# A change to a kernel

A Trainium2 kernel in raw Bass. Each change is traced through the code before it is run; then its result is given, and at the end why.

## The inputs

From the reference program:

~~~python
kernel_name = 'mk_adj_resnorm_d4_adj_r2_b1cbf4'
~~~

The reference program's inputs, by name, type and shape:

~~~text
x: float32 [8, 1024, 128]
adj: float32 [1024, 1024]
L0_gnn_W: float32 [128, 128]
L0_gnn_b_lin: float32 [128]
L0_gnn_b: float32 [128]
L1_gnn_W1: float32 [256, 128]
L1_gnn_b1: float32 [256]
L1_gnn_g1: float32 [256]
L1_gnn_be1: float32 [256]
L1_gnn_W2: float32 [128, 256]
L1_gnn_b2: float32 [128]
L1_gnn_g2: float32 [128]
L1_gnn_be2: float32 [128]
L2_gnn_W: float32 [3, 128, 128]
L2_gnn_bias: float32 [128]
L3_gnn_W: float32 [128, 128]
L3_gnn_a: float32 [256, 1]
~~~

## The kernel

This version passes the check below. Parts that the changes do not touch are left out, as marked.

~~~python
from contextlib import ExitStack
import concourse.bass as bass
from concourse import mybir
P = 128
EPS = 1e-5
DOWN = 2.0 ** -30
BIG = 1e30
NCONST = 7
CLAMP = 1e20
ARENA = 85
WS = P + 4
F32, F32R, BF16 = mybir.dt.float32, mybir.dt.float32r, mybir.dt.bfloat16
ALU, ACT = mybir.AluOpType, mybir.ActivationFunctionType
EQ = ALU.is_equal
class Batch:
    def __init__(self, b, n, p, count):
        self.b, self.n, self.p = b, n, p
        known = isinstance(b, int)
        self.prev = not known or 1 <= b <= count
        self.before_prev = not known or 2 <= b <= count + 1
        self.cur = not known or 0 <= b < count
        self.nxt = not known or b < count - 1
        self.index = b if known else None
        self.after_next = not known or b < count - 2
def before(eng, count, body):
    body(Batch(-1, -1, 1, count))
def batches(eng, count, body):
    body(Batch(0, 0, 0, count))
    later_batches(eng, count, body)
def later_batches(eng, count, body, last=1):
    with eng.Fori(0, (count - 1 - last) // 2) as i:
        body(Batch(i * 2 + 1, i, 1, count))
        body(Batch(i * 2 + 2, i + 1, 0, count))
    for b in range(count - last, count):
        body(Batch(b, b // 2, b % 2, count))
def middle_batches(eng, count, body):
    body(Batch(1, 0, 1, count))
    with eng.Fori(0, (count - 4) // 2) as i:
        body(Batch(i * 2 + 2, i + 1, 0, count))
        body(Batch(i * 2 + 3, i + 1, 1, count))
    for b in range(count - 2, count):
        body(Batch(b, b // 2, b % 2, count))
def after(eng, count, body):
    body(Batch(count, count // 2, 0, count))
def for_batches(eng, count, body):
    before(eng, count, body)
    batches(eng, count, body)
    after(eng, count, body)
def graph_layers(nc, a, out):
    B, N, C = a["x"].shape
    NT = N // P
    HT = NT // 2
    HN = N // 2
    HB = a["w1t"].shape[1] // P
    assert C == P and NT == 8 and HB == 2 and B % 2 == 0
    with ExitStack() as ctx:
        def sb(name, shape, dt=F32):
            return ctx.enter_context(nc.sbuf_tensor(name, shape, dt))
        def sem(name):
            return ctx.enter_context(nc.semaphore(name))
        X = sb("X", [P, B, NT, C])
        AT = sb("AT", [P, NT, N], F32R)
        agHL = sb("agHL", [P, 2, N], F32R)
        G = sb("G", [P, NT, N], BF16)
# ... lines 65 to 95 left out
        with nc.sbuf_tensor("spare", [P, 4, N], F32) as spare:
            pass
        with nc.sbuf_tensor("FR", [P, 2, 2, N], F32R) as FR, nc.sbuf_tensor("arena", [P, ARENA * 256], F32) as arena:
            pass
        H = sb("H", [P, 4, NT, HN], F32R)
        sb("H_rest", [P, (ARENA - 48) * 256])
        def region(kb, size_kb):
            return arena[:, int(kb * 256):int((kb + size_kb) * 256)]
# ... lines 104 to 111 left out
        def attention_regions(xT_kb, hN_kb, width, T_kb, U_kb, PT_kb, PT_step, OT_kb, Y_kb):
            return (region(xT_kb, 4), region(hN_kb, width / 16).rearrange("p (q t c) -> p q t c", q=2, c=width),
                    region(T_kb, 16).rearrange("p (q n) -> p q n", q=4), region(U_kb, 8).rearrange("p (q n) -> p q n", q=2),
                    region(PT_kb, 2 * PT_step).rearrange("p (q n) -> p q n", q=2)[:, :, 0:NT * HN].rearrange(
                        "p q (m n) -> p q m n", m=NT),
                    region(OT_kb, 4).rearrange("p (q n) -> p q n", q=2),
                    region(Y_kb, 4).rearrange("p (q t c) -> p q t c", q=2, c=C))
        REG = {0: attention_regions(8, 12, C, 20, 36, 44, 16, 76, 80), 3: attention_regions(56, 60, WS, 68.25, 16, 0, 24, 40, 44)}
        scol = REG[3][1][:, :, :, C:WS]
        SJ = [dinvb[:], spare[:, 0]]
# ... lines 122 to 124 left out
        DU = agHL[:, 0].rearrange("p (t n) -> p t n", t=NT)
# ... lines 126 to 133 left out
        def ps(name, shape):
            return ctx.enter_context(nc.psum_tensor(name, shape, F32))
# ... lines 136 to 151 left out
        (zn_ok, c_ps, c_y, c_bn, c_mv, c_l, c_ln, c_step, c_nw, c_x, c_xa, t_ps, t_ok, xb_ok, h_ps, h_hi, h_r, h_lo,
         rb_ok) = (sem(n) for n in ("zn_ok c_ps c_y c_bn c_mv c_l c_ln c_step c_nw c_x c_xa t_ps t_ok xb_ok h_ps h_hi "
                                    "h_r h_lo rb_ok").split())
        dc_ok, a_ps, a_y, a_bn, a_mv, a_l, a_ln, a_step, a_nw, e_x, e_x4 = (
            sem(n) for n in "dc_ok a_ps a_y a_bn a_mv a_l a_ln a_step a_nw e_x e_x4".split())
        def att_semaphores(tag, own):
            names = ("zero_done w_done exp_done tr_done pt_done pv_done ot_done back_done bn_done lnexp_done newt_done "
                     "norm_done hn_ps hn_ok nm_ok rs_ok mv_ok l_ok newt_step y0_ok").split() + own.split()
            sems = {n: sem(f"{tag}_{n}") for n in names}
            sems["x_in"] = [sem(f"{tag}_x_in{i}") for i in range(2)]
            return sems
        A0 = att_semaphores("l0", "scores_done ht_ps hi_ok lo_ok")
        A3 = att_semaphores("l3", "leak_done xt_ps xt_ok u_ok sb_ps sj_ok res_ok norm_act norm_dve fin_back "
                            "fin_y fin_bn fin_mv fin_l fin_ln fin_step fin_nw")
        A3["out_ok"] = [sem(f"l3_out_ok{i}") for i in range(2)]
        block = ctx.enter_context(nc.Block())
        def v4(t):
            return t.rearrange("p (t c) -> p t c", c=C)
        def xrow(b, t):
            return X2[:, bass.ds(b * N + t * C, C)]
        def zrow(h, b, c0, n):
            return Z1f[:, bass.ds(b * N + ((1 - h) * 48 * 256 + c0), n)]
        def slot(b):
            return region(48 + 4 * b, 4)
        def h_bank(t):
            return psS[t % 4 // 2][:, t % 2 * HN:(t % 2 + 1) * HN]
        def a_bank(i):
            return psS[1][:, i % 2 * HN:(i % 2 + 1) * HN]
        def last_norm(eng, op, q, r, sem_x):
            for t in {4: (0, 1), 5: (2, 3), 6: (4, 5), 7: (6, 7)}.get(r, ()):
                i = q * NT + t
                if t == 0:
                    eng.wait_ge(a_nw, 2)
                    alone(eng)
                n = op(X[:, 4 + q, t, :], rstdg[:, 1, i:i + 1], nbiasg[:, 1, i:i + 1])
                if t == NT - 1:
                    n.then_inc(sem_x, 1)
        def xall(b):
            return X2[:, bass.ds(b * N, N)]
        def parts(k):
            return FR[:, B % 2] if k.index == B else agHL
        def alone(eng):
            eng.sem_inc(gate, 1)
        CAST_AT = 6
        BACK_AT, Y_AT, LN_EXP_AT, REFINE_AT, NORM_AT = (1, 5), (2, 6), (3, 6), (5, 7), (5, 7)
        def first_pe(pe):
            A = A0
            xT, hN, T, U, PT, OT, Y = REG[0]
            def scores(q, r, s):
                hi, lo = FR[:, q, 0], FR[:, q, 1]
                cs = slice(r * P, (r + 1) * P)
                for ch in range(2):
                    o = psS[r % 2][:, ch * HN:(ch + 1) * HN]
                    cc = slice(ch * HN, (ch + 1) * HN)
                    nc.tensor.matmul(o, hi[:, cs], hi[:, cc], start=True, stop=False)
                    nc.tensor.matmul(o, hi[:, cs], lo[:, cc], start=False, stop=False)
                    mm = nc.tensor.matmul(o, lo[:, cs], hi[:, cc], start=False, stop=True)
                mm.then_inc(A["scores_done"], 1)
            def body(k):
                b, p = k.b, k.p
                for r in range(NT):
                    s = b * NT + r
                    if k.index == B and r == 1:
# ... lines 215 to 218 left out
                        tr.then_inc(db_ps, 1)
                    if k.cur if r < NT - 1 else k.nxt:
                        if r == NT - 1:
                            pe.wait_ge(A["lo_ok"], b * 2 + 4)
                        if k.prev or (k.cur and r >= 1):
                            pe.wait_ge(A["w_done"], s)
                        if r < NT - 1:
                            scores(p, r + 1, s + 1)
                        else:
                            scores(1 - p, 0, s + 1)
                    if k.prev and r == 0 or k.cur and r >= 1:
# ... lines 230 to 239 left out
                    if (k.prev and r <= 4) or (k.cur and r >= 5):
                        j = (r - 1) % 4
                        if j == 0:
# ... lines 243 to 246 left out
                            if r == 5:
                                pe.wait_ge(A["hn_ok"], b * 2 + 2)
                        q = p if r >= 5 else 1 - p
                        hq = (((r - 1) // 4) - 1) % 2
                        for m in (2 * j, 2 * j + 1):
# ... lines 252 to 255 left out
                    if r in BACK_AT and k.prev:
# ... lines 257 to 263 left out
                        elif k.nxt:
                            pe.wait_ge(h32_ok, b * 2 + 4)
                        else:
                            pe.wait_ge(A["y0_ok"], half_no)
                        for t in range(HT):
# ... lines 269 to 273 left out
                    if r in (3, 4):
                        if k.index == -1:
                            pe.wait_ge(w0_ok, 2)
                        if r == 3:
                            pe.wait_ge(A["x_in"][1 - p], (k.n + (1 if p else 0)) * 16 + 16)
                            if k.prev:
                                pe.wait_ge(A["y0_ok"], b * 2 - 1)
                            elif k.cur:
                                pe.wait_ge(A["hn_ok"], b * 2 + 2)
                        else:
                            pe.wait_ge(h32_ok, b * 2 + 3)
                        nc.tensor.matmul(psB[:], w0[:], xtS[:, 1 - p, (r - 3) * HN:(r - 2) * HN],
                                         start=True, stop=True).then_inc(A["ht_ps"], 1)
                    if r in (6, 7):
                        pe.wait_ge(h32_ok, b * 2 + 4)
# ... lines 289 to 297 left out
        def first_act(act):
            A = A0
            xT, hN, T, U, PT, OT, Y = REG[0]
            def aux(b, p, r, cur):
                if r in (3, 4):
                    if cur is False and r == 3:
                        act.wait_ge(w0_ok, 2)
                    act.wait_ge(A["ht_ps"], b * 2 + r)
                    nc.scalar.activation(FR[:, 1 - p, 0, (r - 3) * HN:(r - 2) * HN], psB[:], ACT.Identity,
                                         bias=blin).then_inc(A["hi_ok"], 1)
                    if cur is False and r == 3:
                        act.wait_ge(bsum_ok, 1)
                    nc.scalar.activation(xT[:, (r - 3) * HN:(r - 2) * HN], psB[:], ACT.Identity,
# ... lines 311 to 315 left out
            def ln_exp(b, r):
                h = LN_EXP_AT.index(r)
                half_no = b * 2 - 2 + h
                act.wait_ge(A["mv_ok"], half_no + 1)
                nc.scalar.activation(newt[:, h, 0, 0:HT], mv[:, h, 0:HT, 1], ACT.Ln,
                                     bias=epsc[:]).then_inc(A["l_ok"], 1)
                act.wait_ge(A["l_ok"], half_no + 1)
                nc.scalar.activation(newt[:, h, 1, 0:HT], newt[:, h, 0, 0:HT], ACT.Exp,
                                     scale=-0.5).then_inc(A["lnexp_done"], 1)
            def mask_rows(t):
                act.wait_ge(g_in[t // 2], 16)
                if t == 0:
                    act.wait_ge(setup_ok, 3)
                nc.scalar.activation(G[:, t, :], X[:, t].rearrange("p t c -> p (t c)"), ACT.Identity, bias=one[:],
                                     scale=-1.0, accum_out=deg[:, 0, t:t + 1]).then_inc(g_cast, 1)
            def adj_t_rows(t):
                nc.scalar.activation(AT2[:, bass.ds(t * N, N)], xall(t), ACT.Copy,
                                     accum_out=deg[:, 1, bass.ds(t, 1)]).then_inc(at_cast, 1)
            def body(k):
                b, p = k.b, k.p
                for r in range(NT):
# ... lines 337 to 339 left out
                    if r == 0 and k.cur and k.prev:
                        aux(b - 1, 1 - p, NT - 1, True)
                    if k.index == -1 and r >= HT:
                        mask_rows(r - HT)
# ... lines 344 to 359 left out
                    if k.prev and r in (0, 4):
                        h = 1 if r else 0
                        half_no = b * 2 - 2 + h
                        act.wait_ge(A["pv_done"], half_no + 1)
# ... lines 364 to 386 left out
                    if k.index == -1 and r == NT - 1:
                        aux(b, p, NT - 1, False)
                    if k.index == B and r == 0:
                        act.wait_ge(dinv_ok, 1)
# ... lines 391 to 395 left out
        def first_dve(dve):
            A = A0
# ... lines 398 to 451 left out
        def half_rows(dve, A, Y, b, h):
            alone(dve)
            for t in range(HT):
                y = nc.vector.scalar_tensor_tensor(Y[:, h, t, :], psB[:, t * P:(t + 1) * P],
                                                   rsum[:, h * HT + t:h * HT + t + 1], xrow(b, h * HT + t),
                                                   ALU.mult, ALU.add)
            y.then_inc(A["y0_ok"], 1)
            dve.wait_ge(A["y0_ok"], b * 2 + h + 1)
        def half_stats(dve, A, Y, half_no, h):
            for t in range(HT):
                nc.vector.bn_stats(stats[:, h, t, :], Y[:, h, t, :]).then_inc(A["bn_done"], 1)
            dve.wait_ge(A["bn_done"], half_no * HT + HT)
            alone(dve)
            for t in range(HT):
                m = nc.vector.bn_aggr(mv[:, h, t, :], stats[:, h, t, :])
            m.then_inc(A["mv_ok"], 1)
        def half_refine(dve, A, half_no, h):
            dve.wait_ge(A["lnexp_done"], half_no + 1)
            refine(dve, mv[:, h, 0:HT, 1], mv[:, h, 0:HT, 0], newt[:, h, :, 0:HT], rstd[:, h, 0:HT],
                   nbias[:, h, 0:HT], A["newt_step"], half_no, A["newt_done"])
        def pair_bank(last, i):
            if last and i in (1, 2):
                return psS[0][:, (i - 1) * HN:(i - 1) * HN + 2 * P]
            return psO[:, i % 2 * 2 * P:(i % 2 + 1) * 2 * P]
        def last_pe(pe):
            A = A3
            xT, hN, T, U, PT, OT, Y = REG[3]
            def back(b, h):
                for t in range(HT):
                    tr = nc.tensor.transpose(psB[:, t * P:(t + 1) * P], OT[:, h, t * P:(t + 1) * P], ident[:])
                tr.then_inc(A["back_done"], 1)
            def values_and_scores(tiles):
                for j, t in enumerate(tiles):
                    mm = nc.tensor.matmul(psB[:, j * WS:(j + 1) * WS], xT[:, t * P:(t + 1) * P], w3a[:],
                                          start=True, stop=True)
                mm.then_inc(A["hn_ps"], 1)
            def body(k, steps=range(NT)):
                b, p = k.b, k.p
                for r in steps:
# ... lines 491 to 502 left out
                    if k.prev and r == 0:
# ... lines 504 to 506 left out
                        elif k.cur:
                            pe.wait_ge(A["hn_ok"], b * 3 + 3)
                        else:
                            pe.wait_ge(A["y0_ok"], b * 2 - 2)
                        back(b - 1, 0)
                    if k.nxt and r == 1:
                        if k.prev:
                            pe.wait_ge(A["y0_ok"], b * 2 - 1)
                        else:
                            pe.wait_ge(A["xt_ok"], b * 2 + 3)
                        x_back(1 - p, 1)
                    if k.nxt and r == 2:
# ... lines 519 to 523 left out
                        for q in range(2):
                            mm = nc.tensor.matmul(psS[1 - p][:, q * HN:(q + 1) * HN], w_all, xT[:, q * HN:(q + 1) * HN],
                                                  start=True, stop=True)
                        mm.then_inc(A["sb_ps"], 1)
                    if k.prev and r == 4:
                        pe.wait_ge(A["ot_done"], b * 4)
                        if k.nxt:
                            pe.wait_ge(A["hn_ok"], b * 3 + 4)
                        else:
                            pe.wait_ge(A["y0_ok"], b * 2 - 1)
                        back(b - 1, 1)
                    if k.nxt and r in (3, 5, 6):
# ... lines 536 to 538 left out
                        elif n == 1 and k.prev:
                            pe.wait_ge(A["y0_ok"], b * 2)
                        else:
                            pe.wait_ge(A["hn_ok"], b * 3 + 3 + n)
                        values_and_scores(range(3 * n, min(3 * n + 3, NT)))
# ... lines 544 to 547 left out
                    if k.cur and r >= 3 or k.prev and r <= 2:
                        u = (r - 3) % NT
                        pair, part = u // 2, u % 2
                        bb, q = (b, p) if r >= 3 else (b - 1, 1 - p)
                        last = k.index == B or k.index == B - 1 and r >= 3
                        o = pair_bank(last, pair)
# ... lines 554 to 569 left out
            def x_back(q, half):
                for t in range(HT):
                    tr = nc.tensor.transpose(psB[:, t * P:(t + 1) * P], xs[:, q, half * HT + t, :], ident[:])
                tr.then_inc(A["xt_ps"], 1)
            return body, x_back
        def last_act(act):
            A = A3
            xT, hN, T, U, PT, OT, Y = REG[3]
            def exponential(b, p, r):
                act.wait_ge(A["w_done"], b * NT + r + 1)
                alone(act)
                i = p * NT + r
                nc.scalar.activation(T[:, r % 4, :], T[:, r % 4, :], ACT.Exp, bias=negmax[:, i:i + 1], scale=-1.0,
                                     accum_out=sums[:, i:i + 1]).then_inc(A["exp_done"], 1)
            def rows(b, h):
                act.wait_ge(A["back_done"], b * 2 + 1 + h)
                act.wait_ge(A["rs_ok"], b * 2 + 1 + h)
                act.wait_ge(A["out_ok"][h], b * 16 + 16)
                alone(act)
                for t in range(HT):
                    y = nc.scalar.activation(Y[:, h, t, :], psB[:, t * P:(t + 1) * P], ACT.Copy,
                                             scale=rsum[:, h * HT + t:h * HT + t + 1])
                y.then_inc(A["y0_ok"], 1)
            def ln_exp(half_no, h):
                act.wait_ge(A["mv_ok"], half_no + 1)
                nc.scalar.activation(newt[:, h, 0, 0:HT], mv[:, h, 0:HT, 1], ACT.Ln,
                                     bias=epsc[:]).then_inc(A["l_ok"], 1)
                act.wait_ge(A["l_ok"], half_no + 1)
                nc.scalar.activation(newt[:, h, 1, 0:HT], newt[:, h, 0, 0:HT], ACT.Exp,
                                     scale=-0.5).then_inc(A["lnexp_done"], 1)
            def pair(b, i, last):
                act.wait_ge(A["pv_done"], b * 4 + i + 1)
                nc.scalar.copy(OT[:, i // 2, i % 2 * 2 * P:(i % 2 + 1) * 2 * P],
                               pair_bank(last, i)).then_inc(A["ot_done"], 1)
            def values(b, q, n):
                t0, t1 = 3 * n, min(3 * n + 3, NT)
                act.wait_ge(A["hn_ps"], b * 3 + 4 + n)
                nc.scalar.copy(hN[:, q, t0:t1, :],
                               psB[:, 0:(t1 - t0) * WS].rearrange("p (t c) -> p t c", c=WS)).then_inc(A["hn_ok"], 1)
            def body(k, steps=range(NT), with_exp=True):
                b, p = k.b, k.p
                for r in steps:
# ... lines 612 to 641 left out
            def x_turned(count, half):
                act.wait_ge(A["xt_ps"], count)
                nc.scalar.copy(xT[:, half * HN:(half + 1) * HN], psB[:]).then_inc(A["xt_ok"], 1)
            return body, exponential, x_turned
        def last_dve(dve):
            A = A3
            xT, hN, T, U, PT, OT, Y = REG[3]
            def body(k, steps=range(NT)):
                b, p = k.b, k.p
                for r in steps:
# ... lines 652 to 661 left out
                    if k.cur and r >= 1 or k.prev and r == 0:
                        q, rl = (p, r - 1) if r else (1 - p, NT - 1)
                        dve.wait_ge(A["leak_done"], s)
                        alone(dve)
# ... lines 666 to 684 left out
        def degrees(dve):
            for t in range(NT):
                nc.vector.tensor_tensor_reduce(diag_tmp[:, t, :], G[:, t, t * P:(t + 1) * P], ident[:], 1.0, 0.0,
                                               ALU.mult, ALU.add, deg[:, 2, t:t + 1]).then_inc(diag_ok, 1)
            dve.wait_ge(diag_ok, NT)
            dve.wait_ge(at_cast, NT)
            nc.vector.tensor_scalar(dcol[:], deg[:, 2, :], -1.0, 1.0, ALU.mult, ALU.add).then_inc(dc_ok, 1)
            nc.vector.scalar_tensor_tensor(deg[:, 3, :], deg[:, 2, :], float(N), deg[:, 1, :], ALU.add,
                                           ALU.add).then_inc(dg_ok, 1)
            dve.wait_ge(dg_ok, 1)
            nc.vector.tensor_tensor(deg[:, 3, :], deg[:, 3, :], deg[:, 0, :], ALU.subtract).then_inc(dg_ok, 1)
        def scaled_hi(act, b, p):
            act.wait_ge(A0["norm_done"], b * 2 + 2)
            alone(act)
            for t in range(NT):
                h = nc.scalar.activation(FR[:, p, 0, t * P:(t + 1) * P], xrow(b, t), ACT.Copy, scale=dinv[:, t:t + 1])
            h.then_inc(ahi_ok, 1)
        def scaled_lo(dve, b, p):
            dve.wait_ge(ahi_ok, b + 1)
            alone(dve)
            for t in range(NT):
                lo = nc.vector.scalar_tensor_tensor(FR[:, p, 1, t * P:(t + 1) * P], xrow(b, t), dinv[:, t:t + 1],
                                                    FR[:, p, 0, t * P:(t + 1) * P].bitcast(F32), ALU.mult,
                                                    ALU.subtract)
            lo.then_inc(alo_ok, 1)
        def refine(dve, var, mean, tmp, y_out, nb_out, step, turn, done, eps=EPS):
            y0, q, f = tmp[:, 1], tmp[:, 2], tmp[:, 3]
            nc.vector.tensor_tensor(q, y0, y0, ALU.mult).then_inc(step, 1)
            dve.wait_ge(step, turn * 4 + 1)
            nc.vector.scalar_tensor_tensor(f, var, eps, q, ALU.add, ALU.mult).then_inc(step, 1)
            dve.wait_ge(step, turn * 4 + 2)
            nc.vector.tensor_scalar(q, f, -0.5, 1.5, ALU.mult, ALU.add).then_inc(step, 1)
            dve.wait_ge(step, turn * 4 + 3)
            nc.vector.tensor_tensor(y_out, y0, q, ALU.mult).then_inc(step, 1)
            dve.wait_ge(step, turn * 4 + 4)
            nc.vector.scalar_tensor_tensor(nb_out, mean, -1.0, y_out, ALU.mult, ALU.mult).then_inc(done, 1)
        @block.sync
        def _(sp):
# ... lines 723 to 728 left out
            for i in range(4):
                sp.dma_start(stage[:, 2 * i:2 * i + 2, :], adj_v[:, 2 * i:2 * i + 2, :]).then_inc(g_in[i], 16)
            for dst, name in ((w3, "w3"), (w3t[:], "w3t"), (w1t[:], "w1t"), (acol[:], "acol")):
                sp.dma_start(dst, a[name]).then_inc(consts_in, 16)
            sp.dma_start(w2t[:], a["w2t"].rearrange("(h p) o -> p h o", p=P)).then_inc(consts_in, 16)
            sp.dma_start(wl2[:], a["wl2"].rearrange("k p o -> p k o")).then_inc(consts_in, 16)
            sp.dma_start(bias2[:], a["bias2"].broadcast_to([P, C])).then_inc(consts_in, 16)
            sp.dma_start(xtS[:, 1], xtin[:, N:2 * N]).then_inc(A0["x_in"][1], 16)
            for i in range(4):
                sp.wait_ge(g_cast, 2 * i + 2)
                sp.dma_start(stage[:, 2 * i:2 * i + 2, :], adjt_v[:, 2 * i:2 * i + 2, :]).then_inc(at_in[i], 16)
            def l0(k):
                if k.nxt and k.index not in (-1, 0):
                    sp.wait_ge(A0["ht_ps"], k.b * 2)
                    sp.dma_start(xtS[:, 1 - k.p], xtin[:, bass.ds((k.b + 1) * N, N)]).then_inc(
                        A0["x_in"][1 - k.p], 16)
                if k.cur:
                    sp.wait_ge(at_cast, k.b + 1)
                    alone(sp)
                    if k.index != 0:
                        sp.wait_ge(xr_in, k.b * 16)
                    sp.dma_start(v4(xall(k.b)), xin[:, bass.ds(k.b * NT, NT), :]).then_inc(xr_in, 16)
            for_batches(sp, B, l0)
            def l3_load(b, q):
                sp.dma_start(xs[:, q].rearrange("p t c -> p (t c)"), xall(b)).then_inc(A3["x_in"][q], 16)
            def l3(k, load):
                if load:
                    if k.index is None:
                        sp.wait_ge(e_x4, 4)
                    else:
                        sp.wait_ge(e_x, 3) if k.index == 0 else sp.wait_ge(e_x4, 4)
                    sp.wait_ge(A3["xt_ps"], k.b * 2 + 2)
                    alone(sp)
                    l3_load(k.b + 2, k.p)
                if k.prev:
                    for h in range(2):
                        sp.wait_ge(A3["norm_done"], k.b * 2 - 1 + h)
                        alone(sp)
                        sp.dma_start(outv[:, bass.ds((k.b - 1) * NT + h * HT, HT), :], REG[3][6][:, h]).then_inc(
                            A3["out_ok"][h], 16)
            for b in range(2):
                sp.wait_ge(e_x, b + 1)
                l3_load(b, b)
            l3(Batch(0, 0, 0, B), True)
            with sp.Fori(0, (B - 4) // 2) as i:
                l3(Batch(i * 2 + 1, i, 1, B), True)
                l3(Batch(i * 2 + 2, i + 1, 0, B), True)
            for b in range(B - 3, B):
                l3(Batch(b, b // 2, b % 2, B), b < B - 2)
            sp.wait_ge(A3["norm_done"], 2 * B - 1)
            sp.dma_start(outv[:, (B - 1) * NT:(B - 1) * NT + HT, :], REG[3][6][:, 0]).then_inc(A3["out_ok"][0], 16)
            for i in range(2):
                sp.wait_ge(A3["norm_act"], i + 1)
                sp.wait_ge(A3["norm_dve"], i + 1)
                t0 = (B - 1) * NT + HT + 2 * i
                sp.dma_start(outv[:, t0:t0 + 2, :], REG[3][6][:, 1, 2 * i:2 * i + 2]).then_inc(A3["out_ok"][1], 16)
            for h in range(2):
                sp.wait_ge(A3["out_ok"][h], 16 * (B + 1 + h))
        @block.gpsimd
        def _(pool):
            U = REG[0][3]
            nc.gpsimd.memset(U[:, 0, 0:P], 1.0).then_inc(setup_ok, 1)
            nc.gpsimd.memset(epsc[:], EPS).then_inc(setup_ok, 1)
            nc.gpsimd.memset(one[:], 1.0).then_inc(setup_ok, 1)
            pool.wait_ge(setup_ok, 1)
            nc.gpsimd.affine_select(out=ident[:], in_=U[:, 0, 0:P], compare_op=EQ, fill=0.0, base=0,
                                    pattern=[[-1, P]], channel_multiplier=1).then_inc(ident_ok, 1)
            pool.wait_ge(ident_ok, 1)
            def a_plus_i(t):
                pool.wait_ge(at_cast, t + 1)
                dblk = AT[:, t, t * P:(t + 1) * P]
                nc.gpsimd.tensor_tensor(dblk, dblk.bitcast(F32), ident[:], ALU.add).then_inc(tri_ok, 1)
            def l0(k):
                for r in range(NT):
                    i = k.p * NT + r
                    if k.index == 0 and r == 1:
                        pool.wait_ge(consts_in, 16 * NCONST)
                        nc.gpsimd.tensor_copy(w1HL[:, 0, :], w1t[:]).then_inc(w1_ok, 1)
                        pool.wait_ge(w1_ok, 1)
# ... lines 808 to 825 left out
            def zn(b):
                nc.gpsimd.tensor_scalar(slot(b), slot(b), bnsc[:, 2, 0:1], bnsc[:, 3, 0:1], ALU.mult,
                                        ALU.add).then_inc(zn_ok, 1)
            def x_bias(b):
                pool.wait_ge(t_ps, 2 * b + 2)
                nc.gpsimd.tensor_tensor(X[:, b], X[:, b], bias2[:].unsqueeze(1).broadcast_to([P, NT, C]),
                                        ALU.add).then_inc(xb_ok, 1)
            def x_diag(b):
                pool.wait_ge(h_r, NT * (b + 1))
                pool.wait_ge(xb_ok, b + 1)
                nc.gpsimd.tensor_tensor(X[:, b], X[:, b], v4(slot(b)), ALU.add).then_inc(rb_ok, 1)
            def norm_pool(x, scale, bias):
                return nc.gpsimd.tensor_scalar(x, x, scale, bias, ALU.mult, ALU.add)
# ... lines 839 to 844 left out
                zn(3 + b)
                x_diag(b)
            zn(7)
            for b in range(4, B):
                x_bias(b)
            pool.wait_ge(a_nw, 1)
            for b in range(4):
                alone(pool)
                for t in range(NT):
                    i = b * NT + t
                    n = norm_pool(X[:, b, t, :], rstdg[:, 0, i:i + 1], nbiasg[:, 0, i:i + 1])
                n.then_inc(e_x, 1)
                if b < 2:
                    x_diag(4 + 2 * b)
                    x_diag(5 + 2 * b)
            _, _, T, U, _, _, Y = REG[3]
            pool.wait_ge(a_ps, NT + 4)
            def l3(k):
                for r in range(NT):
                    if r < NT - 2:
                        bound(k.b, k.p, r + 2, k.prev)
                    elif k.nxt:
                        bound(k.b + 1, 1 - k.p, r + 2 - NT, True)
                    if k.prev and r in (3, 7):
                        h = r // 7
                        pool.wait_ge(A3["y0_ok"], k.b * 2 - 1 + h)
                        alone(pool)
                        y = Y[:, h].rearrange("p t c -> p (t c)")
                        nc.gpsimd.tensor_tensor(y, y, X2[:, bass.ds((k.b - 1) * N + h * HN, HN)],
                                                ALU.add).then_inc(A3["res_ok"], 1)
                    if k.index == 0:
                        last_norm(pool, norm_pool, 3, r, e_x4)
                    if k.before_prev and r == 1:
                        half_norm(k.b * 2 - 3, 1)
                    if k.prev and r == 5:
                        half_norm(k.b * 2 - 2, 0)
            def bound(b, p, r, prev):
                if r == 0:
                    pool.wait_ge(A3["sj_ok"], b + 1)
                if r % 3 == 0:
                    pool.wait_ge(A3["hn_ok"], b * 3 + r // 3 + 1)
                if prev or r >= 4:
                    pool.wait_ge(A3["leak_done"], b * NT + r - 3)
                elif r == 3:
                    pool.wait_ge(a_ps, NT + 6)
                alone(pool)
                nc.gpsimd.tensor_scalar(U3[r % 4], SJ[p], 0.2, scol[:, p, r, 1:2], ALU.mult,
                                        ALU.add).then_inc(A3["u_ok"], 1)
            def half_norm(half_no, h):
                pool.wait_ge(A3["newt_done"], half_no + 1)
                alone(pool)
                for t in range(HT):
                    n = norm_pool(Y[:, h, t, :], rstd[:, h, t:t + 1], nbias[:, h, t:t + 1])
                n.then_inc(A3["norm_done"], 1)
            for r in range(2):
                bound(0, 0, r, False)
            l3(Batch(0, 0, 0, B))
            middle_batches(pool, B, l3)
            half_norm(2 * B - 3, 1)
            half_norm(2 * B - 2, 0)
        @block.tensor
        def _(pe):
# ... lines 907 to 910 left out
            def keep_running(bank, count):
                for _ in range(count):
                    nc.tensor.matmul(bank, AT[:, 0, HN:HN + P], AT[:, 1, HN:N], start=True, stop=True)
            pe.wait_ge(consts_in, 16 * NCONST)
            zbanks = (psT[0], psT[1], psO, psB)
# ... lines 916 to 942 left out
            pe.wait_ge(z_ok, 4 * B + 3)
            nc.tensor.matmul(psO[:, 0:2], w3t[:], acol[:], start=True, stop=True).then_inc(wa_ps, 1)
            keep_running(psS[1][:, 0:HN], 18)
            def l1b(k):
                if not k.cur:
                    return
                b, p = k.b, k.p
                if k.prev:
                    pe.wait_ge(z2_ok, b * 2)
                for q in range(2):
                    pe.wait_ge(relu_ok, b * 4 + q * 2 + 2)
                    for h in range(HB):
                        mm = nc.tensor.matmul(psS[p][:, q * HN:(q + 1) * HN], w2t[:, h, :],
                                              zrow(h, b, q * HN, HN), start=(h == 0), stop=(h == HB - 1))
                    mm.then_inc(z2_ps, 1)
            for_batches(pe, B, l1b)
            def c_tr(b):
                pe.wait_ge(zn_ok, b + 1)
                if b:
                    pe.wait_ge(c_y, 2 * b)
                for t in range(NT):
                    tr = nc.tensor.transpose((psO if t < HT else psB)[:, t % HT * P:(t % HT + 1) * P],
                                             slot(b)[:, t * P:(t + 1) * P], ident[:])
                tr.then_inc(c_ps, 1)
            def x_tr(b):
                for q in range(2):
                    pe.wait_ge(c_xa if q else c_x, b + 1)
                    if b:
                        pe.wait_ge(t_ok, 2 * b - 1 + q)
                    for t in range(HT):
                        tr = nc.tensor.transpose(psT[q][:, t * P:(t + 1) * P], X[:, b, q * HT + t, :], ident[:])
                    tr.then_inc(t_ps, 1)
            def h_mm(b):
                for t in range(NT):
                    i = b * NT + t
                    if t % HT == 0:
                        pe.wait_ge(t_ok, 2 * b + 1 + t // HT)
                    if i >= 4:
                        pe.wait_ge(h_lo, i - 3)
                    if b == 4 and t == 2:
                        pe.wait_ge(a_y, NT)
                    nc.tensor.matmul(h_bank(t)[:, 0:3 * C], slot(b)[:, t * P:(t + 1) * P], wl2f, start=True,
                                     stop=True).then_inc(h_ps, 1)
            def agg(g, nb):
                i = g * NT + nb
# ... lines 988 to 1016 left out
            for b in range(4, B):
                h_mm(b)
            (l3, x_back), first, zeroth = last_pe(pe), Batch(-1, -1, 1, B), Batch(0, 0, 0, B)
            prep = {1: (1,), 2: (2, 3), 3: (5,), 4: (6, 7)}
            for nb in range(NT):
                agg(1, nb)
                if nb == 0:
                    pe.wait_ge(A3["x_in"][0], 16)
                    x_back(0, 0)
                l3(first, prep.get(nb, ()))
                if nb == 5:
                    l3(zeroth, (0,))
            pe.wait_ge(a_y, 2 * NT)
            l3(zeroth, range(1, NT))
            middle_batches(pe, B, l3)
            last = Batch(B, B // 2, 0, B)
            l3(last, range(2))
            for i in range(2):
                pe.wait_ge(A3["ot_done"], 4 * B - 1 + i)
# ... lines 1036 to 1039 left out
                if i == 0:
                    l3(last, (2,))
        @block.scalar
        def _(act):
            act.preload_act_table_set("natural_log_exp_and_others")
            for_batches(act, B, first_act(act))
            def ln_exp(src, tmp, bias, l, l_value, done):
                nc.scalar.activation(tmp[:, 0], src, ACT.Ln, bias=bias).then_inc(l, 1)
                act.wait_ge(l, l_value)
                nc.scalar.activation(tmp[:, 1], tmp[:, 0], ACT.Exp, scale=-0.5).then_inc(done, 1)
            zbanks = (psT[0], psT[1], psO, psB)
            act.sem_inc(z_ok, 4)
            def l1a(k):
# ... lines 1053 to 1059 left out
                if k.nxt and k.index not in (-1, 0):
                    act.wait_ge(ag_ps, b * 2)
                    scaled_hi(act, b + 1, 1 - p)
                for bb in {B - 1: (), B: (B - 2, B - 1)}.get(k.index, (b - 1,) if k.prev else ()):
                    for i in range(4):
                        h, q = i % 2, i // 2
# ... lines 1066 to 1073 left out
            def l1b(k):
                b, p = k.b, k.p
                if k.nxt:
                    for i in range(2 * HB):
                        z = zrow(i % HB, b + 1, i // HB * HN, HN)
                        nc.scalar.activation(z, z, ACT.Relu, bias=bnsc[:, 1, i % HB:i % HB + 1],
                                             scale=bnsc[:, 0, i % HB:i % HB + 1]).then_inc(relu_ok, 1)
# ... lines 1081 to 1083 left out
            def c_lnexp(b):
                act.wait_ge(c_mv, b + 1)
                ln_exp(mv[:, 0, :, 1], newt[:, 0], epsc[:], c_l, b + 1, c_ln)
            def c_norm(b):
                act.wait_ge(c_nw, b + 1)
                alone(act)
                for t in range(HT, NT):
                    n = nc.scalar.activation(X[:, b, t, :], Yc[b % 2][:, t, :], ACT.Identity, bias=nbias[:, 0, t:t + 1],
                                             scale=rstd[:, 0, t:t + 1])
                n.then_inc(c_xa, 1)
            def x_t(b):
                for q in range(2):
                    act.wait_ge(t_ps, 2 * b + 1 + q)
                    nc.scalar.copy(slot(b)[:, q * HN:(q + 1) * HN], psT[q][:]).then_inc(t_ok, 1)
            def h_hi_diag(b, ts):
                for t in ts:
                    cs = slice(b % 4 * C, b % 4 * C + C)
                    act.wait_ge(h_ps, b * NT + t + 1)
                    nc.scalar.copy(H[:, 0:2, t, cs],
                                   h_bank(t)[:, C:3 * C].rearrange("p (k c) -> p k c", k=2)).then_inc(h_hi, 1)
                    nc.scalar.activation(slot(b)[:, t * P:(t + 1) * P], h_bank(t)[:, 0:C], ACT.Copy,
                                         scale=dcol[:, t:t + 1]).then_inc(h_r, 1)
            def g_lnexp(g):
                act.wait_ge(a_mv, NT * (g + 1))
                ln_exp(mvg[:, :, 1], newtg, epsc[:], a_l, g + 1, a_ln)
            def norm_act(x, scale, bias):
                return nc.scalar.activation(x, x, ACT.Identity, bias=bias, scale=scale)
            c_lnexp(0)
            act.wait_ge(dc_ok, 1)
            c_norm(0)
            for b in range(4):
                x_t(b)
                h_hi_diag(b, range(0, HT))
                c_lnexp(b + 1)
                h_hi_diag(b, range(HT, NT))
                c_norm(b + 1)
            for b in range(4, B):
                x_t(b)
                if b < B - 1:
                    c_lnexp(b + 1)
                    c_norm(b + 1)
            for b in range(4, B):
                h_hi_diag(b, range(NT))
                if b == 4:
                    g_lnexp(0)
            l3, exponential, x_turned = last_act(act)
            act.wait_ge(rb_ok, B)
            x_turned(1, 0)
            l3(Batch(-1, -1, 1, B))
            exponential(0, 0, 0)
            exponential(0, 0, 1)
            l3(Batch(0, 0, 0, B), range(2), False)
            exponential(0, 0, 2)
            g_lnexp(1)
            l3(Batch(0, 0, 0, B), (2,), False)
            exponential(0, 0, 3)
            l3(Batch(0, 0, 0, B), (3,), False)
            for r in range(HT, NT):
                l3(Batch(0, 0, 0, B), (r,))
                last_norm(act, norm_act, 2, r, e_x4)
            middle_batches(act, B, l3)
            l3(Batch(B, B // 2, 0, B), range(4))
            for i in range(2):
                ts = slice(2 * i, 2 * i + 2)
                act.wait_ge(A3["fin_mv"], i + 1)
                nc.scalar.activation(newt[:, 1, 0, ts], mv[:, 1, ts, 1], ACT.Ln, bias=epsc[:]).then_inc(A3["fin_l"], 1)
                act.wait_ge(A3["fin_l"], i + 1)
                nc.scalar.activation(newt[:, 1, 1, ts], newt[:, 1, 0, ts], ACT.Exp,
                                     scale=-0.5).then_inc(A3["fin_ln"], 1)
            for i in range(2):
                t = 2 * i
                act.wait_ge(A3["fin_nw"], i + 1)
                alone(act)
                norm_act(REG[3][6][:, 1, t, :], rstd[:, 1, t:t + 1], nbias[:, 1, t:t + 1]).then_inc(A3["norm_act"], 1)
        @block.vector
        def _(dve):
            dve.wait_ge(w0_in, 32)
            nc.vector.tensor_scalar(w0[:], w0[:], DOWN, None, ALU.mult).then_inc(w0_ok, 1)
            nc.vector.tensor_scalar(cols[:, 0:2], cols[:, 0:2], DOWN, None, ALU.mult).then_inc(w0_ok, 1)
            dve.wait_ge(w0_ok, 2)
            nc.vector.tensor_tensor(bsum, blin, b0c, ALU.add).then_inc(bsum_ok, 1)
            for_batches(dve, B, first_dve(dve))
            dve.sem_inc(ag_ok, 2)
            dve.sem_inc(z2_ok, 2)
            def l1a(k):
                b, p = k.b, k.p
                if k.prev:
                    for q in range(2):
                        cs = slice(q * HN, (q + 1) * HN)
                        dve.wait_ge(ag_ps, b * 2 - 1 + q)
                        nc.vector.tensor_tensor(agS[:, 1 - p, cs], psS[1 - p][:, cs], dinvb[:, cs],
# ... lines 1175 to 1180 left out
                if k.nxt and k.index not in (-1, 0):
                    scaled_lo(dve, b + 1, 1 - p)
                for bb in {B - 1: (), B: (B - 2, B - 1)}.get(k.index, (b - 1,) if k.prev else ()):
                    for i in range(4):
                        h, q = i % 2, i // 2
# ... lines 1186 to 1242 left out
            def c_norm(b):
                dve.wait_ge(c_ln, b + 1)
                if b:
                    dve.wait_ge(c_xa, b)
                refine(dve, mv[:, 0, :, 1], mv[:, 0, :, 0], newt[:, 0], rstd[:, 0, :], nbias[:, 0, :], c_step, b, c_nw)
                dve.wait_ge(c_nw, b + 1)
                alone(dve)
                for t in range(HT):
                    n = nc.vector.tensor_scalar(X[:, b, t, :], Yc[b % 2][:, t, :], rstd[:, 0, t:t + 1],
                                                nbias[:, 0, t:t + 1], ALU.mult, ALU.add)
                n.then_inc(c_x, 1)
            def h_low(b, ts):
                for t in ts:
                    cs = slice(b % 4 * C, b % 4 * C + C)
                    dve.wait_ge(h_hi, b * NT + t + 1)
                    dve.wait_ge(h_r, b * NT + t + 1)
                    nc.vector.tensor_tensor(H[:, 2:4, t, cs],
                                            h_bank(t)[:, C:3 * C].rearrange("p (k c) -> p k c", k=2),
                                            H[:, 0:2, t, cs].bitcast(F32), ALU.subtract).then_inc(h_lo, 1)
# ... lines 1262 to 1277 left out
            def g_refine(g):
                dve.wait_ge(a_mv, NT * (g + 1))
                dve.wait_ge(a_ln, g + 1)
                refine(dve, mvg[:, :, 1], mvg[:, :, 0], newtg, rstdg[:, g], nbiasg[:, g], a_step, g, a_nw)
            nc.vector.tensor_scalar(slot(0), slot(0), bnsc[:, 2, 0:1], bnsc[:, 3, 0:1], ALU.mult,
                                    ALU.add).then_inc(zn_ok, 1)
            c_stats(0)
            c_norm(0)
            for b in range(4):
                c_stats(b + 1)
                h_low(b, range(0, HT))
                c_norm(b + 1)
                h_low(b, range(HT, NT))
            for nb in range(NT):
                g_stats(0, nb)
                if nb < 6:
                    (c_norm if nb % 2 else c_stats)(5 + nb // 2)
            for b in range(4, B):
                h_low(b, range(NT))
                if b == 4:
                    g_refine(0)
            def norm_dve(x, scale, bias):
                return nc.vector.tensor_scalar(x, x, scale, bias, ALU.mult, ALU.add)
            dve.wait_ge(g3_ok, NT)
            for h in range(2):
                dve.sem_inc(A3["out_ok"][h], 16)
            l3 = last_dve(dve)
            for nb in range(HT):
                g_stats(1, nb)
            for r in range(NT):
                if r < HT:
                    g_stats(1, HT + r)
                l3(Batch(0, 0, 0, B), (r,))
                if r == HT:
                    g_refine(1)
                for q in range(2):
                    last_norm(dve, norm_dve, q, r, e_x4)
            def l3_later(k):
                l3(k, range(2))
                if k.index is None:
                    dve.wait_ge(e_x4, 4)
                l3(k, range(2, NT))
            middle_batches(dve, B, l3_later)
            l3(Batch(B, B // 2, 0, B), (0,))
            Y = REG[3][6]
            dve.wait_ge(A3["back_done"], 2 * B - 1)
            dve.wait_ge(A3["rs_ok"], 2 * B - 1)
            dve.wait_ge(A3["out_ok"][0], 16 * B)
            half_rows(dve, A3, Y, B - 1, 0)
            half_stats(dve, A3, Y, 2 * B - 2, 0)
            dve.wait_ge(A3["exp_done"], B * NT)
            nc.vector.reciprocal(rsum[:, HT:NT], sums[:, NT + HT:2 * NT]).then_inc(A3["rs_ok"], 1)
            half_refine(dve, A3, 2 * B - 2, 0)
            dve.wait_ge(A3["rs_ok"], 2 * B)
            dve.wait_ge(A3["out_ok"][1], 16 * B)
            for i in range(2):
                dve.wait_ge(A3["fin_back"], i + 1)
                alone(dve)
                for t in range(2):
                    c = 2 * i + t
                    y = nc.vector.scalar_tensor_tensor(Y[:, 1, c, :], psT[i][:, t * P:(t + 1) * P],
                                                       rsum[:, HT + c:HT + c + 1], xrow(B - 1, HT + c), ALU.mult,
                                                       ALU.add)
                y.then_inc(A3["fin_y"], 1)
                dve.wait_ge(A3["fin_y"], i + 1)
                for c in (2 * i, 2 * i + 1):
                    nc.vector.bn_stats(stats[:, 1, c, :], Y[:, 1, c, :]).then_inc(A3["fin_bn"], 1)
                dve.wait_ge(A3["fin_bn"], 2 * i + 2)
                alone(dve)
                for c in (2 * i, 2 * i + 1):
                    m = nc.vector.bn_aggr(mv[:, 1, c, :], stats[:, 1, c, :])
                m.then_inc(A3["fin_mv"], 1)
            for i in range(2):
# ... lines 1351 to 1355 left out
                alone(dve)
                norm_dve(Y[:, 1, t, :], rstd[:, 1, t:t + 1], nbias[:, 1, t:t + 1]).then_inc(A3["norm_dve"], 1)
def kernel(x, adj, L0_gnn_W, L0_gnn_b_lin, L0_gnn_b, L1_gnn_W1, L1_gnn_b1, L1_gnn_g1, L1_gnn_be1, L1_gnn_W2,
           L1_gnn_b2, L1_gnn_g2, L1_gnn_be2, L2_gnn_W, L2_gnn_bias, L3_gnn_W, L3_gnn_a):
# ... lines 1360 to 1362 left out
    def lay(v):
        return np.ascontiguousarray(np.asarray(v))
# ... lines 1365 to 1371 left out
    }
    nc = bacc.Bacc("TRN2", target_bir_lowering=False, num_devices=1)
    aps = {n: nc.dram_tensor(f"{n}_dram", v.shape, mybir.dt.from_np(v.dtype), kind="ExternalInput").ap()
           for n, v in arrays.items()}
    out = nc.dram_tensor("out_dram", x.shape, F32, kind="ExternalOutput").ap()
# ... lines 1377 to 1380 left out
~~~

## The check

Each version is built for the chip and then run in the instruction-level simulator with its race detector on. The run must end, and the outputs must be finite and agree with the reference within bounds. A version can fail by a data race, a semaphore race, a deadlock, NaN or inf, wrong values, a read of memory that it has not written, or a refusal by the build. The simulator fills memory that was never written with NaN and refuses most reads of bytes that still belong to an earlier tile.

## Change 1, to the kernel above

~~~diff
--- before.py
+++ after.py
@@ -756,7 +756,7 @@
                     if k.index is None:
                         sp.wait_ge(e_x4, 4)
                     else:
-                        sp.wait_ge(e_x, 3) if k.index == 0 else sp.wait_ge(e_x4, 4)
+                        sp.wait_ge(e_x, 3 + k.index) if k.index < 2 else sp.wait_ge(e_x4, 4)
                     sp.wait_ge(A3["xt_ps"], k.b * 2 + 2)
                     alone(sp)
                     l3_load(k.b + 2, k.p)
@@ -769,12 +769,13 @@
             for b in range(2):
                 sp.wait_ge(e_x, b + 1)
                 l3_load(b, b)
-            l3(Batch(0, 0, 0, B), True)
+            for b in range(2):
+                l3(Batch(b, 0, b, B), True)
             with sp.Fori(0, (B - 4) // 2) as i:
-                l3(Batch(i * 2 + 1, i, 1, B), True)
                 l3(Batch(i * 2 + 2, i + 1, 0, B), True)
-            for b in range(B - 3, B):
-                l3(Batch(b, b // 2, b % 2, B), b < B - 2)
+                l3(Batch(i * 2 + 3, i + 1, 1, B), True)
+            for b in range(B - 2, B):
+                l3(Batch(b, b // 2, b % 2, B), False)
             sp.wait_ge(A3["norm_done"], 2 * B - 1)
             sp.dma_start(outv[:, (B - 1) * NT:(B - 1) * NT + HT, :], REG[3][6][:, 0]).then_inc(A3["out_ok"][0], 16)
             for i in range(2):
@@ -872,7 +873,7 @@
                         y = Y[:, h].rearrange("p t c -> p (t c)")
                         nc.gpsimd.tensor_tensor(y, y, X2[:, bass.ds((k.b - 1) * N + h * HN, HN)],
                                                 ALU.add).then_inc(A3["res_ok"], 1)
-                    if k.index == 0:
+                    if k.index == 1:
                         last_norm(pool, norm_pool, 3, r, e_x4)
                     if k.before_prev and r == 1:
                         half_norm(k.b * 2 - 3, 1)
@@ -1140,8 +1141,12 @@
             l3(Batch(0, 0, 0, B), (3,), False)
             for r in range(HT, NT):
                 l3(Batch(0, 0, 0, B), (r,))
-                last_norm(act, norm_act, 2, r, e_x4)
-            middle_batches(act, B, l3)
+            def l3_norm(k):
+                for r in range(NT):
+                    l3(k, (r,))
+                    if k.index == 1:
+                        last_norm(act, norm_act, 2, r, e_x4)
+            middle_batches(act, B, l3_norm)
             l3(Batch(B, B // 2, 0, B), range(4))
             for i in range(2):
                 ts = slice(2 * i, 2 * i + 2)
@@ -1310,13 +1315,15 @@
                 l3(Batch(0, 0, 0, B), (r,))
                 if r == HT:
                     g_refine(1)
-                for q in range(2):
-                    last_norm(dve, norm_dve, q, r, e_x4)
+                last_norm(dve, norm_dve, 0, r, e_x4)
             def l3_later(k):
                 l3(k, range(2))
                 if k.index is None:
                     dve.wait_ge(e_x4, 4)
-                l3(k, range(2, NT))
+                for r in range(2, NT):
+                    l3(k, (r,))
+                    if k.index == 1:
+                        last_norm(dve, norm_dve, 1, r, e_x4)
             middle_batches(dve, B, l3_later)
             l3(Batch(B, B // 2, 0, B), (0,))
             Y = REG[3][6]
~~~

### Trace

1. Hunks in order.
 - sync `l3`: a known index below 2 waits `e_x >= 3 + k.index`, otherwise `e_x4 >= 4`. This gates loads from `X` into `xs`.
 - sync loop: batches 0 and 1 unrolled, then pairs (2,3),(4,5), then B-2 and B-1 without a load.
 - gpsimd: `last_norm` q=3 (`X[:, 7]`) moves from batch 0 to batch 1.
 - scalar: `last_norm` q=2 (`X[:, 6]`) moves to batch 1, through the new `l3_norm`.
 - vector: q=0 (`X[:, 4]`) stays in batch 0. q=1 (`X[:, 5]`) moves to batch 1, steps 2 to 7 issued singly.

2. Which B? `last_norm` writes `X[:, 4 + q]` for q 0..3, and the kernel uses `for b in range(4, B)` and `zn(7)`, so B = 8. The sync loop runs (8-4)//2 = 2 trips: k = 2,3 and 4,5. With the unrolled 0, 1 and the tail 6, 7, each batch occurs once. Loads go to k+2 = 2,3,4,5,6,7, after the two initial loads of 0 and 1. Stores of k-1 cover 0 to 6, and the code after the loop stores 7. No batch is skipped or repeated.

3. Parity and arguments. `Batch(b, 0, b, B)` gives (0,0,0) and (1,0,1). The trips give (2, n=1, p=0) and (3, n=1, p=1), then (4, 2, 0) and (5, 2, 1). `l3_load(k.b + 2, k.p)` sends batch 3 to `xs[:, 1]` and batch 4 to `xs[:, 0]`, so parity is right and the `x_in[q]` counts keep their old sequence.

4. Is a load of un-normalised rows possible?
 - k=0 loads batch 2 after `e_x >= 3`. Only the gpsimd loop `for b in range(4)` increments `e_x`, after batch b's norm, so 3 means batches 0 to 2 are done.
 - k=1 loads batch 3 after `e_x >= 4`, met by batch 3's norm.
 - k=2, whose index is None, loads batch 4 after `e_x4 >= 4`.
 - `e_x4` gets one increment each from q = 0, 1, 2, 3, four in total, so 4 is reached only with all of them done, whichever comes last. Loads 5 to 7 follow.
 The lines `n.then_inc(sem_x, 1)` and `sp.wait_ge(e_x4, 4)` close it.

5. Is one increment on the last tile enough? `last_norm` puts `then_inc` only on t = 7, the second op at r = 7. On scalar and vector the earlier tiles lie in earlier steps of the same in-order queue. The Trainium skill's GPSIMD page says the Q7 cores are not barriered between consecutive instructions, but that completion requires all eight cores. Each core runs its shares in order, so completion of tile 7 covers the earlier tiles. The operands of `norm_pool` are per-partition, with no crossing between cores.

6. Are `rstdg[:, 1]` and `nbiasg[:, 1]` ready in batch 1? At t = 0 (r = 4) each engine runs `eng.wait_ge(a_nw, 2)`. `g_refine(1)` raises `a_nw` to 2 on vector at r == HT of batch 0, before that vector step's `last_norm`. In batch 1 it is earlier still in vector's program. No printed later line rewrites group 1. Closed.

7. Do the conditions fire once? `middle_batches` starts with `Batch(1, 0, 1, count)`, index 1. Its Fori bodies have index None and its tail 6 and 7. So `k.index == 1` fires once on gpsimd, scalar and vector. Scalar batch 0 still runs its steps through `(r,)`. `l3_norm` calls `l3(k, (r,))` with the default `with_exp=True`, as `l3(k)` did, and the printed header `for r in steps` carries no state between steps. Vector's batch 1 runs `range(2)` and then 2..7, the same order.

8. Who else touches `X[:, 5]` to `X[:, 7]` during batches 0 and 1? The gpsimd residual reads `X2[:, (k.b - 1) * N ...]`, which is batch 0 at k=1 and batch 4 first at k=5. By then `y0_ok` for batch 4 has passed through `rows`, back, pv, the projections and the `xs` load, all behind `e_x4 >= 4`. The final `half_rows` on vector reads batch 7, and vector itself waited `e_x4 >= 4` from k=2 on. During batches 0 and 1 the writers of group 1 before the norm are in `g_stats`, partly left out. `g_refine(1)` waits `a_mv`, NT*2, and so follows their statistics.

9. Could the vector wait deadlock? At k=2 vector runs steps 0 and 1, then waits `e_x4 >= 4`. Its own q=0 and q=1 are already issued. Scalar's q=2 needs its step k=1, r=7. The printed call order places exponential r with step r, and that waits `w_done >= b*NT + r + 1` = 16. Vector treats tile rl = 7 of batch 1 at k=2, r=0 (`q, rl = ... (1 - p, NT - 1)`), which is before the wait. The split at `range(2)` leaves that step ahead.

10. gpsimd's q=3 needs k=1, r=7. Before it, `bound(2, 0, 1, True)` waits `leak_done >= 16 + 1 - 3` = 14, a batch-1 tile. At r=6, `bound(2, 0, 0, True)` waits `sj_ok >= 3`, `hn_ok >= 7` and `leak_done >= 13`, all preparation done during k=1. The residual at r=7 waits `y0_ok >= 2`, from scalar `rows(0, 1)`, gated by `back_done >= 2` (tensor k=1, r=4), `rs_ok >= 2` and `out_ok[1] >= 16`, which vector's `sem_inc` supplies. None of the printed waits is a vector step past k=2, r=1. The unseen bodies of `last_act` and `last_dve` are not guessed at.

11. Could sync close a ring? At k=1 it loads batch 3 first, needing `e_x` 4 and `xt_ps >= 4`, the latter from tensor's turn of batch 1 at k=0. Previously this load waited `e_x4`. With the moved norms that would have been late, but the new wait is on `e_x`. It then stores batch 0, waiting `norm_done` 1 and 2: gpsimd k=1 r=5 and k=2 r=1. The second `half_norm` needs `newt_done >= 2` from vector. If vector sits at its `e_x4` wait, the four increments still arrive by step 9 and step 10 without sync's store. Load 4 at k=2 serves batch 4, whose turning belongs to preparation around tensor k=3. No printed batch-1 step needs it.

12. `xs` reuse. Load 4 overwrites `xs[:, 0]` after `xt_ps >= 6`, both halves of batch 2 turned. That count line is unchanged, as is load 3 behind `xt_ps >= 4`.

13. `alone(...)` adds to `gate` once per `last_norm`, q by q, so the total is unchanged. No new operand kinds appear: the same tensors on the same engines, gpsimd without PSUM.

14. Weighing. No fault was found in order, counts or coverage. The riskiest new accesses are the late norms of `X[:, 5]` to `X[:, 7]` against the load of batches 4 and up, closed by `sp.wait_ge(e_x4, 4)`. The remaining risk is a circular wait through left-out steps at vector's k=2 wait, which the printed `range(2)` split answers. The forecast is that the version passes.

Verdict before the run: it passes the check (chance of passing: 87 in 100).

### Result

The version passed the check. It also gave the right result on a Trainium2 chip.

## Why change 1 passed

A near version deadlocked:

~~~text
DeadlockException: Deadlock detected!
simulate(): machine quiescent with 8 timeline(s) still parked — deadlock:
  Core 0: ACT waits for PE, PE waits for SP, SP waits for ACT.
  The program has branches, so an instruction said to be still to come may never run.
  Core 0: ACT is stuck at I-5702 (TensorCopy, kernel.py:644): l3_xt_ps (Sem236) is 6 and must be >= 7. PE I-3260 (Matmult, kernel.py:572) would add 1, but comes 4 instructions after I-3256, where PE is stuck; 5 more instructions would add to it.
[cut]
~~~

From that version to this one:

~~~diff
--- before.py
+++ after.py
@@ -770,10 +770,11 @@
                 sp.wait_ge(e_x, b + 1)
                 l3_load(b, b)
-            l3(Batch(0, 0, 0, B), True)
+            for b in range(2):
+                l3(Batch(b, 0, b, B), True)
             with sp.Fori(0, (B - 4) // 2) as i:
-                l3(Batch(i * 2 + 1, i, 1, B), True)
                 l3(Batch(i * 2 + 2, i + 1, 0, B), True)
-            for b in range(B - 3, B):
-                l3(Batch(b, b // 2, b % 2, B), b < B - 2)
+                l3(Batch(i * 2 + 3, i + 1, 1, B), True)
+            for b in range(B - 2, B):
+                l3(Batch(b, b // 2, b % 2, B), False)
             sp.wait_ge(A3["norm_done"], 2 * B - 1)
             sp.dma_start(outv[:, (B - 1) * NT:(B - 1) * NT + HT, :], REG[3][6][:, 0]).then_inc(A3["out_ok"][0], 16)
~~~

The easiest break was sync's load of batch 3, issued at k=1. The change moves the norms of `X[:, 5]`, `X[:, 6]` and `X[:, 7]` into batch 1, so `e_x4` reaches 4 only when scalar, vector and gpsimd pass r=7 there. Scalar cannot get that far without batch 3: the near run stops it at `l3_xt_ps` 6, needing 7. Each batch adds two turns, so 7 is the first half of batch 3.

In the near version `Batch(i * 2 + 1, i, 1, B)` sat in the `Fori`, so its index was None and sync waited `sp.wait_ge(e_x4, 4)` before that load. The message prints the ring: ACT waits for PE, PE for SP, SP for ACT. The semaphores behind the last two links are not printed; likely they are `x_in[1]` and `e_x4`.

Here batch 1 is unrolled with index 1, so `sp.wait_ge(e_x, 3 + k.index)` asks for `e_x >= 4`, which gpsimd's loop over batches 0 to 3 supplies without scalar's batch-1 norm. That count still covers the bytes loaded, since batch 3 is normalised by its fourth increment. Batches 4 to 7 keep the `e_x4` wait, from k=2 on. The rule, that a wait must not need an increment lying behind its own result, comes from the code and the message. The version also gave the right result on a chip; the near version on a chip is not run.

The trace in hindsight. Step 11 decided it, with step 4: load 3 now waits `e_x`, not `e_x4`. Step 11 is false in "With the moved norms that would have been late": kept in the loop, that wait deadlocks, as the near run shows, with `l3_xt_ps` at 6 and 7 needed. Step 14 placed the remaining risk at "vector's k=2 wait"; the near run shows the ring through sync's k=1 wait. Step 9 listed scalar's path to r=7 without its wait on batch 3's turn, and rested on left-out bodies for where the exponentials run. Step 11's placing of batch 4's turn "around tensor k=3" also rested on left-out lines. The result settles the open doubt of a circular wait for this version.

To carry over. When work that raises a semaphore is moved to a later batch, check each earlier wait on it, including what a loop body with an unknown index selects, for a load that the moved work's own engine needs before it gets there.
